# A change to a kernel

A Trainium2 kernel in raw Bass for eight cores. Each change is traced through the code before it is run; then its result is given, and at the end why.

## The inputs

The reference program's inputs, by name, type and shape, before any split over the cores:

~~~text
x: float32 [2, 2048, 512]
ctx_1024: float32 [2, 77, 512]
mask_SxS_ik1: int32 [2048, 2048]
mask_BxS2_ik0: int32 [2, 77]
L0_xattn_q_w: float32 [512, 512]
L0_xattn_q_b: float32 [512]
L0_xattn_k_w: float32 [512, 512]
L0_xattn_k_b: float32 [512]
L0_xattn_v_w: float32 [512, 512]
L0_xattn_v_b: float32 [512]
L0_xattn_o_w: float32 [512, 512]
L0_xattn_o_b: float32 [512]
L0_xattn_cq_w: float32 [512, 512]
L0_xattn_cq_b: float32 [512]
L0_xattn_ck_w: float32 [512, 512]
L0_xattn_ck_b: float32 [512]
L0_xattn_cv_w: float32 [512, 512]
L0_xattn_cv_b: float32 [512]
L0_xattn_co_w: float32 [512, 512]
L0_xattn_co_b: float32 [512]
L0_xattn_lin1_w: float32 [512, 2048]
L0_xattn_lin1_b: float32 [2048]
L0_xattn_lin2_w: float32 [2048, 512]
L0_xattn_lin2_b: float32 [512]
L0_xattn_ln1_g: float32 [512]
L0_xattn_ln1_b: float32 [512]
L0_xattn_ln2_g: float32 [512]
L0_xattn_ln2_b: float32 [512]
L0_xattn_ln3_g: float32 [512]
L0_xattn_ln3_b: float32 [512]
L1_xattn_Wq: float32 [512, 1024]
L1_xattn_bq: float32 [1024]
L1_xattn_Wk: float32 [512, 1024]
L1_xattn_bk: float32 [1024]
L1_xattn_Wv: float32 [512, 1024]
L1_xattn_bv: float32 [1024]
L1_xattn_Wo: float32 [1024, 512]
L1_xattn_bo: float32 [512]
L1_xattn_gamma: float32 [512]
L1_xattn_beta: float32 [512]
~~~

## The kernel

This version passes the check below. Parts that the changes do not touch are left out, as marked.

~~~python
from contextlib import ExitStack
import concourse.bass as bass
from concourse import mybir
F32 = mybir.dt.float32
F32R = mybir.dt.float32r
BF16 = mybir.dt.bfloat16
I32 = mybir.dt.int32
ALU = mybir.AluOpType
ACT = mybir.ActivationFunctionType
AX = mybir.AxisListType
CORES = 8
P = 128
B, S, D = 2, 2048, 512
SHARE = B * S // CORES
PER_BATCH = S // SHARE
T = SHARE // P
KC = D // P
# ... lines 18 to 25 left out
CTX = 77
# ... lines 27 to 34 left out
JH = P // HD0
# ... lines 36 to 42 left out
LAGS = 4, 9, 11, 12, 13, 15, 16
class Banks:
    def __init__(self, psum, ready, read):
        self.psum, self.ready, self.read = psum, ready, read
        self.at, self.fills, self.turn, self.last = {}, [0] * 8, 0, [None] * 8
    def plan(self, names, banks=None, wide=False):
# ... lines 49 to 61 left out
        bank = self.at[name][1]
        self.fills[bank] += 1
        self.last[bank] = bank, self.fills[bank]
    def pair(self, name):
        bank = self.at[name][1]
        return self.psum[:, bank:bank + 2, :]
    def bank(self, name):
        return self.psum[:, self.at[name][1], :]
    def read_of(self, name):
        return self.read[self.at[name][1]]
    def claim(self, pe, name):
        for bank, fills in self.at[name][3]:
            pe.wait_ge(self.read[bank], fills)
        return self.bank(name)
    def made(self, name):
        return self.at[name][0] + 1
    def drained(self, name):
        return self.at[name][2]
# ... lines 80 to 83 left out
class Ring:
    def __init__(self, raw, halves, loaded, hi_done, split):
        self.raw, self.halves, self.loaded, self.hi_done, self.split = raw, halves, loaded, hi_done, split
        self.units, self.index, self.pieces, self.whole = [], {}, {}, [0, 0]
# ... lines 88 to 105 left out
    def load_piece(self, sp, name, piece):
        u, n = self.index[name], KC // len(self.pieces[name])
        c = piece * n
        sp.dma_start(self.raw[u % 2][:, c:c + n, :].rearrange("p c n -> p (c n)"),
                     self.units[u][0][:, c * BANK:(c + n) * BANK]).then_inc(self.pieces[name][piece], 16)
    def split_value(self, s, c):
        return 4 * (s // 2) + c + 1
    def load(self, sp, name):
        u = self.index[name]
        if u >= 2:
            _, s, done, _ = self.units[u - 2]
            if s is None:
                sp.wait_ge(*done)
            else:
                sp.wait_ge(self.split[s % 2], self.split_value(s, 3))
        sp.dma_start(self.raw[u % 2][:, :, :].rearrange("p c n -> p (c n)"), self.units[u][0]).then_inc(
            self.loaded[u % 2], 16)
    def round(self, eng, name, parts=range(KC), copy=False):
        u = self.index[name]
        s = self.units[u][1]
        if 0 in parts and s >= 2:
            eng.wait_ge(*[x for x in self.units if x[1] == s - 2][0][2])
        for c in parts:
            self.arrived(eng, name, c)
            hi, src = self.halves[s % 2][0][:, c, :], self.raw[u % 2][:, c, :]
            if copy:
                eng.tensor_copy(hi, src).then_inc(self.hi_done[s % 2], 1)
            else:
                eng.activation(hi, src, ACT.Copy).then_inc(self.hi_done[s % 2], 1)
    def rest(self, eng, name, parts=range(KC)):
        u = self.index[name]
        s = self.units[u][1]
        for c in parts:
            eng.wait_ge(self.hi_done[s % 2], self.split_value(s, c))
            eng.tensor_tensor(self.halves[s % 2][1][:, c, :], self.raw[u % 2][:, c, :],
                              self.halves[s % 2][0][:, c, :].bitcast(F32), ALU.subtract).then_inc(
                                  self.split[s % 2], 1)
    def wait_split(self, pe, name, c):
        s = self.units[self.index[name]][1]
        pe.wait_ge(self.split[s % 2], self.split_value(s, c))
# ... lines 146 to 154 left out
class Core:
# ... lines 156 to 160 left out
        self.banks = Banks(psum, self.sem("bank_ready"), [self.sem(f"bank{b}_read") for b in range(8)])
    def sem(self, name):
        return self.ctx.enter_context(self.nc.semaphore(name))
    def keep(self, name, shape, dt=F32):
        size = 2 if dt == BF16 else 4
        for n in shape[1:]:
            size *= n
        t = self.nc.alloc_sbuf_tensor_at(name, shape, dt, offset=self.top)
        self.top += -(-size // 32) * 32
        return t
# ... lines 171 to 222 left out
def cross_order(blocks, amid, ahead=0):
    pieces = 2 * blocks
    turn, weigh, product, total, norm, flip, flipped = LAGS
# ... lines 226 to 234 left out
        for (what, part), lag in late:
# ... lines 236 to 244 left out
        self.made = k.sem("constants_made")
# ... lines 246 to 259 left out
    def sync(self, sp):
        sp.dma_start(self.columns[:, :], self.k.a["columns"]).then_inc(self.columns_in, 16)
        sp.dma_start(self.context[:, :, :].rearrange("p c n -> p (c n)"), self.k.a["context_t"]).then_inc(
            self.context_in, 16)
# ... lines 264 to 267 left out
class Choice:
    def __init__(self, k, setup):
        self.k, self.setup = k, setup
        self.mask = [k.at(f"mask{b}", kb, [P, T, KEYS], I32) for b, kb in enumerate((132, 140, 120, 120))]
        self.first = k.at("first_row", 128, [P, WIN], I32)
# ... lines 273 to 279 stand in the diff
        self.seen, self.step = k.sem("mask_seen"), k.sem("choice_step")
    def sync_row(self, sp):
        sp.dma_start(self.row[:, :], self.k.a["mask_first"].unsqueeze(0)).then_inc(self.row_in, 16)
    def sync_first(self, sp):
        sp.dma_start(self.first[:, :], self.k.a["mask_first"].partition_broadcast(P)).then_inc(self.first_in, 16)
    def sync_mask(self, sp, b):
        sp.dma_start(self.mask[b][:, :, :].rearrange("p t n -> p (t n)"),
                     self.k.a["mask_blocks"][b * P:(b + 1) * P, :]).then_inc(self.mask_in[b], 16)
    def vector_bias(self, dve):
        dve.wait_ge(self.row_in, 16)
        dve.tensor_scalar(self.bias[:, :], self.row[:, :], 0.0, -BIG, ALU.not_equal, ALU.mult).then_inc(
            self.bias_made, 1)
    def vector_look(self, dve, b):
        dve.wait_ge(self.mask_in[b], 16)
# ... lines 294 to 306 left out
    def vector_decide(self, dve):
        dve.wait_ge(self.seen, self.SEEN)
        dve.tensor_reduce(self.bad[:, 0:1], self.least[:, 0:NB], AX.X, ALU.min).then_inc(self.step, 1)
        dve.wait_ge(self.step, 1)
        dve.scalar_tensor_tensor(self.bad[:, 1:2], self.bad[:, 0:1], 0.0, self.least[:, NB:NB + 1], ALU.is_equal,
                                 ALU.add).then_inc(self.step, 1)
        dve.wait_ge(self.step, 2)
        dve.scalar_tensor_tensor(self.bad[:, 0:1], self.least[:, NB + 1:NB + 2], 0.0, self.bad[:, 1:2],
                                 ALU.not_equal, ALU.add).then_inc(self.step, 1)
    def tensor(self, pe):
        banks = self.k.banks
        out = banks.claim(pe, "verdict")
        pe.wait_ge(self.setup.made, Setup.MADE)
        pe.wait_ge(self.step, 3)
        pe.matmul(out[0:HD0, 0:2], self.setup.ones[:, :], self.bad[:, :], start=True, stop=True).then_inc(
            banks.ready, 1)
# ... lines 323 to 331 stand in the diff
        self.x_raw = k.at("own_x_t", 84, [P, KC, SHARE])
        self.x = k.halves_at("own_xt", 92, [P, KC, SHARE])
        self.wx_raw = k.at("window_x", 120, [P, KC, WIN])
        self.wx = k.halves_at("window_xt", 108, [P, KC, WIN])
# ... lines 336 to 354 left out
    def sync_v_row(self, sp):
        sp.dma_start(self.v_row[:, :], self.k.a["v_b"].partition_broadcast(P)).then_inc(self.v_row_in, 16)
    def evicted(self, sp, name):
        banks = self.k.banks
        for o in range(KC):
            sp.wait_ge(banks.read_of(f"{name}{o}"), banks.drained(f"{name}{o}"))
# ... lines 361 to 370 left out
    def sync_bias(self, sp, j):
        sp.wait_ge(self.rows_one, 2 * j + 2)
        sp.wait_ge(self.choice.bias_made, 1)
        sp.dma_start(self.keys[96:97, j, :, :].bitcast(F32),
                     self.choice.bias[:, :].unsqueeze(1).to_broadcast([1, KC, WIN])).then_inc(self.stacks_in[j], 16)
# ... lines 376 to 391 left out
    def tensor_q(self, pe):
        self.chunks(pe, "q", "q", self.x, self.x_split)
# ... lines 394 to 401 left out
        last = product(pe, out, [h[:, c, t * P:(t + 1) * P] for h in self.wx], [h[:, c, :] for h in w],
                       c == 0, c == KC - 1)
# ... lines 404 to 419 left out
    def scalar_q(self, act):
        act.wait_ge(self.setup.columns_in, 16)
        for o in range(KC):
            self.scalar_chunk(act, "q", self.q_hi, o)
# ... lines 424 to 438 left out
    def vector_q(self, dve):
        dve.wait_ge(self.setup.columns_in, 16)
        for o in range(KC):
            self.vector_chunk(dve, "q", self.q_hi, o)
# ... lines 443 to 450 left out
    def vector_v(self, dve, t):
        k = self.k
        dve.wait_ge(self.v_row_in, 16)
        dve.wait_ge(k.banks.ready, k.banks.made(f"v{t}"))
        dve.tensor_tensor(self.v[:, t, :], k.banks.bank(f"v{t}"), self.v_row[:, :], ALU.add).then_inc(
            k.banks.read_of(f"v{t}"), 1)
class Context:
    def __init__(self, k, setup, name, heads, hd, k_units, v_units, kb, row_kb, raw_kb):
# ... lines 459 to 463 left out
        self.ng = self.w // P
# ... lines 465 to 467 left out
        self.row = k.at(f"{name}_v_row", row_kb, [CTX, self.w])
        self.row_in = k.sem(f"{name}_v_row_in")
    def sync(self, sp, unit):
        sp.dma_start(self.raw[unit][:, :, :].rearrange("p c n -> p (c n)"), self.k.a["weights"][WEIGHT[unit]]).then_inc(
            self.raw_in[unit], 16)
# ... lines 473 to 478 left out
    def plan_k(self, units=None, banks=None):
        self.k.banks.plan([f"{self.name}_k{u}" for u in units or range(len(self.k_units))], banks)
    def plan_v(self, units=None, banks=None):
        self.k.banks.plan([f"{self.name}_v{u}" for u in units or range(len(self.v_units))], banks)
    def tensor_k(self, pe, units=None):
# ... lines 484 to 498 left out
    def tensor_v(self, pe, units=None):
# ... lines 500 to 507 left out
        last = pe.matmul(out[0:CTX, :], self.setup.context[:, c, :], w[:, c, :], start=c == 0, stop=c == KC - 1)
        if c == KC - 1:
            last.then_inc(k.banks.ready, 1)
    def vector_k(self, dve, units=None):
        banks = self.k.banks
# ... lines 513 to 520 left out
    def vector_v(self, dve):
        banks = self.k.banks
        dve.wait_ge(self.row_in, 16)
        for u in range(len(self.v_units)):
            name = f"{self.name}_v{u}"
            dve.wait_ge(banks.ready, banks.made(name))
            dve.tensor_tensor(self.v[:, u * BANK:(u + 1) * BANK], banks.bank(name)[0:CTX, :],
                              self.row[:, u * BANK:(u + 1) * BANK], ALU.add).then_inc(banks.read_of(name), 1)
class Attention:
    SCALE = float(HD0) ** -0.5
    def __init__(self, k, setup, proj, choice, context):
        self.k, self.setup, self.proj, self.choice, self.context = k, setup, proj, choice, context
        self.weights = [k.at(f"weights{c}", 84 + 8 * c, [P, KC, SHARE]) for c in range(WT)]
        self.both = k.at("weights_added", 108, [P, KC, SHARE])
        self.av, self.sums, self.spread = (
            k.at(n, kb, [P, SHARE]) for n, kb in (("weighed", 78), ("sum_rows", 80), ("inverse_spread", 82)))
# ... lines 537 to 543 left out
        self.hi_done, self.split = k.sem("att_hi"), k.sem("att_split")
        self.out = proj.nat["q"]
        banks = k.banks
        for what, n in attention_order():
# ... lines 548 to 572 left out
        banks, proj, ident = self.k.banks, self.proj, self.setup.ident
        for what, n in attention_order():
# ... lines 575 to 651 left out
        banks = self.k.banks
# ... lines 653 to 662 left out
    def wait_exp(self, eng, n):
        for name in (f"s{n}", f"s{n - 1}"):
            eng.wait_ge(self.k.banks.read_of(name), self.k.banks.drained(name))
    def scalar_rows(self, act, j):
        banks = self.k.banks
# ... lines 668 to 672 left out
    def scalar_send(self, act, j):
        banks = self.k.banks
        act.wait_ge(self.proj.rows_one, 2 * j + 2)
        act.wait_ge(banks.read_of(f"m{j}"), banks.drained(f"m{j}"))
        act.dma_start(self.proj.q[97:98, j, :, :].bitcast(F32).rearrange("a o n -> a (o n)"),
                      self.most_row[j % 2][:, :].bitcast(F32)).then_inc(self.rows_in[j], 16)
    def scalar_av(self, act, j):
        banks = self.k.banks
        act.wait_ge(banks.ready, banks.made(f"av{j}"))
        if j > 0:
            act.wait_ge(banks.read_of(f"i{j - 1}"), banks.drained(f"i{j - 1}"))
        act.activation(self.av[:, :], banks.bank(f"av{j}"), ACT.Copy).then_inc(banks.read_of(f"av{j}"), 1)
    def scalar_sums(self, act, j):
        banks = self.k.banks
# ... lines 687 to 690 left out
    def scalar_hi(self, act, j):
        banks = self.k.banks
# ... lines 693 to 695 left out
        if j < JH - 1:
            act.wait_ge(banks.read_of(f"i{j}"), banks.drained(f"i{j}"))
            act.activation(self.out[0][:, j, :], self.quotient[:, :], ACT.Copy).then_inc(self.hi_done, 1)
            return
        for half in range(2):
            cols = slice(half * SHARE // 2, (half + 1) * SHARE // 2)
            act.wait_ge(banks.read_of(f"i{j}"), banks.drained(f"i{j}") + half)
            act.activation(self.out[0][:, j, cols], self.quotient[:, cols], ACT.Copy).then_inc(self.hi_done, 1)
    def vector_near(self, dve, n):
        banks = self.k.banks
# ... lines 706 to 709 left out
    def vector_invert(self, dve, j):
        banks = self.k.banks
# ... lines 712 to 714 left out
        dve.wait_ge(banks.read_of(f"t{j}"), banks.drained(f"t{j}"))
        dve.tensor_copy(self.spread[:, :].rearrange("p (t o r) -> p t o r", o=KC, r=HD0),
                        self.one[:, :, :].unsqueeze(3).to_broadcast([P, T, KC, HD0])).then_inc(self.repeated, 1)
    def vector_divide(self, dve, j):
        banks = self.k.banks
        dve.wait_ge(banks.ready, banks.made(f"i{j}"))
        dve.wait_ge(banks.read_of(f"av{j}"), banks.drained(f"av{j}"))
        if j > 0:
            dve.wait_ge(self.split, j)
        if j < JH - 1:
            dve.tensor_tensor(self.quotient[:, :], self.av[:, :], banks.bank(f"i{j}"), ALU.mult).then_inc(
# ... lines 726 to 731 left out
    def lo_last(self, dve):
        j = JH - 1
        for half in range(2):
            cols = slice(half * SHARE // 2, (half + 1) * SHARE // 2)
            dve.wait_ge(self.hi_done, j + 1 + half)
            dve.tensor_tensor(self.out[1][:, j, cols], self.quotient[:, cols], self.out[0][:, j, cols].bitcast(F32),
                              ALU.subtract).then_inc(self.split, 1)
    def lo(self, eng, j):
        eng.wait_ge(self.hi_done, j + 1)
        eng.tensor_tensor(self.out[1][:, j, :], self.quotient[:, :], self.out[0][:, j, :].bitcast(F32),
                          ALU.subtract).then_inc(self.split, 1)
    def gpsimd_add(self, pool, j, o):
        banks = self.k.banks
# ... lines 745 to 749 left out
class AllKeys:
    SCALE = Attention.SCALE
    def __init__(self, k, setup, proj):
# ... lines 753 to 761 left out
        self.banks = Banks(k.banks.psum, k.sem("all_ready"), [k.sem(f"all_bank{b}_read") for b in range(8)])
        self.jobs = [("q", 0)] + [("k", b) for b in range(NB)] + [("v", b) for b in range(NB)]
        self.units = [(qt, o, j) for qt in range(T) for o in range(KC) for j in range(JH)]
# ... lines 765 to 768 left out
        self.w_in, self.x_in, self.row_in, self.mask_in = (k.sem(f"all_{n}_in") for n in ("w", "x", "v_row", "mask"))
        self.biased, self.lowest, self.exped, self.inverted, self.normed, self.hi_done = (
            k.sem(f"all_{n}") for n in ("mask_bias_made", "lowest", "exp_done", "inverted", "normed", "hi_done"))
    def sync(self, sp):
        banks, a = self.banks, self.k.a
        sp.dma_start(self.v_row[:, :], a["v_b"].partition_broadcast(P)).then_inc(self.row_in, 16)
        for n, (name, b) in enumerate(self.jobs):
            if n > 0:
                sp.wait_ge(banks.ready, banks.made(f"p{n - 1}3"))
            if b == 0:
                sp.dma_start(self.w[:, :, :].rearrange("p c n -> p (c n)"), a["weights"][WEIGHT[name]]).then_inc(
                    self.w_in, 16)
            src = a["x_t"] if name == "q" else a["x_blocks"][b * P:(b + 1) * P, :]
            sp.dma_start(self.x[:, :, :].rearrange("p c n -> p (c n)"), src).then_inc(self.x_in, 16)
        for t in range(T):
            if t > 0:
                sp.wait_ge(self.biased, t)
            sp.dma_start(self.mask[:, :, :], a["mask_blocks"].rearrange("(b p) n -> p b n", p=P)[
                :, :, t * KEYS:(t + 1) * KEYS]).then_inc(self.mask_in, 16)
    def tensor(self, pe):
        banks, ident = self.banks, self.setup.ident
# ... lines 790 to 800 left out
        for i in range(4):
            pe.wait_ge(banks.read_of(f"p{len(self.jobs) - 1}{i}"), banks.drained(f"p{len(self.jobs) - 1}{i}"))
        for n, (qt, o, j) in enumerate(self.units):
# ... lines 804 to 808 left out
            for b in range(NB):
                out = banks.claim(pe, f"t{n}_{b}")
                pe.wait_ge(self.normed, n + 1)
# ... lines 812 to 815 left out
            out = banks.claim(pe, f"o{n}")
            for b in range(NB):
                pe.wait_ge(banks.read_of(f"t{n}_{b}"), banks.drained(f"t{n}_{b}"))
            h = o * JH + j
            for c in range(S // P):
# ... lines 821 to 826 stand in the diff
            act.wait_ge(self.lowest, n + 1)
            act.activation(self.weights[:, :], self.weights[:, :], ACT.Exp, bias=self.low[:, :], scale=-1.0,
                           accum_out=self.sum[:, :]).then_inc(self.exped, 1)
            rows = slice(o * HD0, (o + 1) * HD0)
            act.wait_ge(banks.ready, banks.made(f"o{n}"))
            act.activation(self.out[0][rows, j, qt * P:(qt + 1) * P], banks.bank(f"o{n}")[rows, 0:P],
                           ACT.Copy).then_inc(self.hi_done, 1)
    def vector(self, dve):
        banks = self.banks
        dve.wait_ge(self.row_in, 16)
# ... lines 837 to 847 left out
        for n, (qt, o, j) in enumerate(self.units):
            if o == 0 and j == 0:
                dve.wait_ge(self.mask_in, 16 * (qt + 1))
# ... lines 851 to 859 left out
            for b in range(NB):
                dve.wait_ge(banks.read_of(f"s{n}_{b}"), banks.drained(f"s{n}_{b}"))
# ... lines 862 to 865 left out
            dve.tensor_scalar(self.weights[:, :], self.weights[:, :], self.inverse[:, :], None, ALU.mult).then_inc(
                self.normed, 1)
            for b in range(NB):
                dve.wait_ge(banks.ready, banks.made(f"t{n}_{b}"))
                dve.tensor_copy(self.weights_t[:, b * KT:(b + 1) * KT, :], banks.bank(f"t{n}_{b}").rearrange(
                    "p (c q) -> p c q", q=P)).then_inc(banks.read_of(f"t{n}_{b}"), 1)
            rows, cols = slice(o * HD0, (o + 1) * HD0), slice(qt * P, (qt + 1) * P)
            dve.wait_ge(self.hi_done, n + 1)
# ... lines 874 to 881 stand in the diff
        self.stats = k.stats
        self.mean_var, self.var_eps, self.rstd = k.mean_var, k.var_eps, k.rstd
        self.rows_in = k.sem(f"{name}_rows_in")
        self.biased, self.stats_done, self.var_done = (
            k.sem(f"{name}_{n}") for n in ("residual_biased", "stats_done", "variance_done"))
        self.rstd_steps, self.gained, self.normed = (
            k.sem(f"{name}_{n}") for n in ("rstd_steps", "gained", "normed"))
        self.hi_done = k.sem(f"{name}_xt_hi")
    def y(self, t):
        return f"{self.name}_y{t}"
# ... lines 892 to 895 left out
        for what, t in self.ENDS:
            self.k.banks.plan([self.y(t) if what == "y" else self.xn(t)])
    def sync_rows(self, sp):
        for row, src in zip(self.rows, ("bias", "gain", "shift")):
            sp.dma_start(row[:, :], self.k.a[f"{self.name}_{src}"].partition_broadcast(P)).then_inc(self.rows_in, 16)
    def pool_bias(self, pool, t, before=None):
# ... lines 902 to 905 left out
    def vector(self, dve, t):
        self.vector_sum(dve, t)
        self.vector_norm(dve, t)
    def vector_sum(self, dve, t):
        banks, x = self.k.banks, self.x[:, t, :]
# ... lines 911 to 913 left out
        dve.wait_ge(banks.read_of(self.y(t)), banks.drained(self.y(t)))
# ... lines 915 to 933 left out
    def turn(self, pe, t):
        banks = self.k.banks
        out = banks.claim(pe, self.xn(t))
        pe.wait_ge(self.normed, t + 1)
# ... lines 938 to 940 left out
    def scalar_turned(self, act, t):
        banks = self.k.banks
        act.wait_ge(banks.ready, banks.made(self.xn(t)))
        act.activation(self.xt[0][:, :, t * P:(t + 1) * P], banks.bank(self.xn(t)).rearrange("p (c q) -> p c q", q=P),
                       ACT.Copy).then_inc(self.hi_done, 1)
    def vector_turned(self, dve, t):
        banks = self.k.banks
        dve.wait_ge(self.hi_done, t + 1)
        dve.tensor_tensor(self.xt[1][:, :, t * P:(t + 1) * P], banks.bank(self.xn(t)).rearrange("p (c q) -> p c q", q=P),
                          self.xt[0][:, :, t * P:(t + 1) * P].bitcast(F32), ALU.subtract).then_inc(
                              banks.read_of(self.xn(t)), 1)
    def vector_all(self, dve):
        for what, t in (("norm", 0), ("norm", 1), ("turned", 0), ("norm", 2), ("turned", 1), ("norm", 3),
                        ("turned", 2), ("turned", 3)):
            if what == "norm":
                self.vector(dve, t)
            else:
                self.vector_turned(dve, t)
    def wait_turned(self, pe, tiles=range(T)):
        banks = self.k.banks
        for t in tiles:
            pe.wait_ge(banks.read_of(self.xn(t)), banks.drained(self.xn(t)))
class Join:
    def __init__(self, k, att, tail):
        self.k, self.att, self.tail = k, att, tail
        tail.plan_ends()
    def tensor(self, pe):
        k, tail = self.k, self.tail
        w = k.ring.of("o")
        pe.wait_ge(self.att.split, JH + 1)
        for what, t in tail.ENDS:
            if what == "x":
                tail.turn(pe, t)
            else:
                out = k.banks.claim(pe, tail.y(t))
                for c in range(KC):
                    if t == 0:
                        k.ring.wait_split(pe, "o", c)
                    last = product(pe, out, [h[:, c, t * P:(t + 1) * P] for h in self.att.out],
                                   [h[:, c, :] for h in w], c == 0, c == KC - 1)
                last.then_inc(k.banks.ready, 1)
class Cross:
    def __init__(self, k, setup, name, heads, hd, context, before, tail, q_units, o_units, q_kb, at, kd_kb, sc_kb,
                 pt_kb, small_kb, mask_kb=None, amid=None, filler=None):
        self.k, self.setup, self.name, self.hd, self.context = k, setup, name, hd, context
        self.before, self.tail, self.q_units, self.o_units, self.masked = before, tail, q_units, o_units, mask_kb is not None
        self.ng, self.hg = heads * hd // P, P // hd
# ... lines 988 to 992 left out
        self.att = at
# ... lines 994 to 999 left out
        self.zeroed, self.kd_hi, self.kd_split = (k.sem(f"{name}_kd_{n}") for n in ("zeroed", "hi", "split"))
        self.q_hi, self.maxed, self.negated, self.inverted, self.weighted, self.att_hi = (
            k.sem(f"{name}_{n}") for n in ("q_hi", "maxed", "negated", "inverted", "weighted", "att_hi"))
        if self.masked:
# ... lines 1004 to 1006 left out
            self.mask_in, self.mask_made = k.sem("context_mask_in"), k.sem("mask_row_made")
    def plan(self):
        banks = self.k.banks
# ... lines 1010 to 1013 left out
        for what, n in self.order():
# ... lines 1015 to 1040 left out
    def scalar_kd(self, act):
        banks = self.k.banks
        act.wait_ge(self.zeroed, 2)
        for u in range(len(self.context.k_units)):
            name = f"{self.context.name}_k{u}"
            act.wait_ge(banks.read_of(name), banks.drained(name))
        for h in range(self.hg):
            (hi, _), src = self.blocks(h)
            act.activation(hi, src, ACT.Copy).then_inc(self.kd_hi, 1)
# ... lines 1050 to 1056 left out
    def vector_mask(self, dve):
        dve.wait_ge(self.mask_in, 16)
        for h in range(4):
            dve.tensor_scalar(self.mask_row[:, h, :], self.mask_i[:, :], 0.0, -BIG, ALU.is_equal,
                              ALU.mult).then_inc(self.mask_made, 1)
# ... lines 1062 to 1074 left out
    def tensor_q(self, pe):
        for o in range(self.ng):
            if o == 2:
                self.before.turn(pe, T - 1)
            self.query(pe, o, 0)
    def tensor(self, pe):
        k, banks, name = self.k, self.k.banks, self.name
# ... lines 1082 to 1085 left out
        for what, n in self.order():
# ... lines 1087 to 1147 left out
    def scalar_q(self, act, o, half):
        banks, name = self.k.banks, f"{self.name}_q{o}_{half}"
        act.wait_ge(banks.ready, banks.made(name))
        col = COLUMN["cq" if self.name == "cross" else "q1"] + o
        cols = slice(half * SHARE // 2, (half + 1) * SHARE // 2)
        act.activation(self.q[0][:, o, cols], banks.bank(name)[:, cols], ACT.Identity,
                       bias=self.setup.columns[:, col:col + 1]).then_inc(self.q_hi, 1)
    def vector_q(self, dve, o, half):
        banks, name = self.k.banks, f"{self.name}_q{o}_{half}"
        dve.wait_ge(self.q_hi, half * self.ng + o + 1)
        col = COLUMN["cq" if self.name == "cross" else "q1"] + o
        cols = slice(half * SHARE // 2, (half + 1) * SHARE // 2)
        dve.scalar_tensor_tensor(self.q[1][:, o, cols], banks.bank(name)[:, cols], self.setup.columns[:, col:col + 1],
                                 self.q[0][:, o, cols].bitcast(F32), ALU.add, ALU.subtract).then_inc(
                                     banks.read_of(name), 1)
    def scalar(self, act):
        banks, name = self.k.banks, self.name
        for what, n in self.order(SCALAR_AHEAD):
# ... lines 1166 to 1193 left out
    def vector(self, dve, between):
        banks, name = self.k.banks, self.name
# ... lines 1196 to 1198 left out
        for what, n in self.order(VECTOR_AHEAD):
# ... lines 1200 to 1222 left out
            elif what == "weigh":
# ... lines 1224 to 1226 left out
                dve.tensor_tensor(self.att[1][:, b * KC:(b + 1) * KC, cols], banks.bank(
                    f"{name}_o{t}{b}").rearrange("p (c q) -> p c q", q=P),
                    self.att[0][:, b * KC:(b + 1) * KC, cols].bitcast(F32), ALU.subtract).then_inc(
# ... lines 1230 to 1245 left out
        for what, n in self.order():
# ... lines 1247 to 1254 left out
class Feed:
    RING = 3
    def __init__(self, k, setup, before, tail):
        self.k, self.setup, self.before, self.tail = k, setup, before, tail
        self.h = k.halves_at("hidden", 62, [P, NF, SHARE])
        self.raw = k.at("hidden_raw", 126, [P, self.RING, SHARE])
        self.hi_done, self.split, self.used = k.sem("hidden_hi"), k.sem("hidden_split"), k.sem("lin2_used")
# ... lines 1262 to 1264 left out
    def tensor_up(self, pe):
        k = self.k
        for f in range(4):
            w = k.ring.of(f"lin1_{f}")
            for first, end in ((0, T // 2), (T // 2, T)) if f == 0 else ((0, T),):
# ... lines 1270 to 1272 left out
                for oo in range(KC):
                    name = f"h{f * KC + oo}"
                    out = k.banks.claim(pe, name) if first == 0 else k.banks.bank(name)
                    for c in range(KC):
                        if oo == 0 and first == 0:
                            k.ring.wait_split(pe, f"lin1_{f}", c)
# ... lines 1279 to 1284 left out
    def tensor_down(self, pe):
        k = self.k
        for f in range(4):
            w = k.ring.of(f"lin2_{f}")
            for t in range(T):
                out = k.banks.claim(pe, self.tail.y(t)) if f == 0 else k.banks.bank(self.tail.y(t))
                for c in range(KC):
                    if t == 0:
                        k.ring.wait_split(pe, f"lin2_{f}", c)
                        pe.wait_ge(self.split, f * KC + c + 1)
# ... lines 1295 to 1302 left out
    def scalar(self, act, f):
        banks = self.k.banks
        for o in range(f * KC, (f + 1) * KC):
            bias = self.setup.columns[:, COLUMN["lin1"] + o:COLUMN["lin1"] + o + 1]
            act.wait_ge(banks.ready, banks.made(f"h{o}"))
            act.activation(self.h[0][:, o, :], banks.bank(f"h{o}"), ACT.Relu, bias=bias).then_inc(self.hi_done, 1)
            if o >= self.RING:
                act.wait_ge(self.split, o - self.RING + 1)
            act.activation(self.raw[:, o % self.RING, :], banks.bank(f"h{o}"), ACT.Relu, bias=bias).then_inc(
                banks.read_of(f"h{o}"), 1)
    def gpsimd(self, pool, between):
        banks = self.k.banks
        for o in range(NF):
            between(o)
            pool.wait_ge(self.hi_done, o + 1)
            pool.wait_ge(banks.read_of(f"h{o}"), banks.drained(f"h{o}"))
            pool.tensor_tensor(self.h[1][:, o, :], self.raw[:, o % self.RING, :], self.h[0][:, o, :].bitcast(F32),
                               ALU.subtract).then_inc(self.split, 1)
def build(nc, a, out):
    with ExitStack() as ctx:
        k = Core(nc, ctx, a, out)
        ready = k.banks.ready
        raw = [k.keep(f"weights_raw{s}", [P, KC, BANK]) for s in range(2)]
        halves = [[k.keep(f"weights_{h}{s}", [P, KC, BANK], F32R) for h in ("hi", "lo")] for s in range(2)]
        k.ring = Ring(raw, halves, *([k.sem(f"unit_{n}{s}") for s in range(2)] for n in ("loaded", "hi", "split")))
# ... lines 1328 to 1332 left out
        k.stream = k.at("stream", 16, [P, T, D])
# ... lines 1334 to 1337 left out
        c1 = Context(k, setup, "c1", H1, HD1, ["k1_0", "k1_1"], ["v1_0", "v1_1"], 30, 0,
                     {"v1_0": 116, "v1_1": 124})
        banks = k.banks
        choice = Choice(k, setup)
        proj = Projections(k, setup, choice)
        att = Attention(k, setup, proj, choice, c0)
        everywhere = AllKeys(k, setup, proj)
        tail1 = Tail(k, setup, "ln1", k.stream, rows0, xt)
        join = Join(k, att, tail1)
        tail2 = Tail(k, setup, "ln2", k.stream, rows1, xt)
        cross = Cross(k, setup, "cross", H0, HD0, c0, tail1, tail2, ["cq"], ["co"], 62, att.out, 78, 88, 98, 114,
# ... lines 1349 to 1351 left out
        tail3 = Tail(k, setup, "ln3", k.stream, rows0, xt)
        feed = Feed(k, setup, tail2, tail3)
        tail4 = Tail(k, setup, "ln4", k.stream, rows1, None)
        second = Cross(k, setup, "second", H1, HD1, c1, tail3, tail4, ["q1_0", "q1_1"], ["o1_0", "o1_1"], 62,
# ... lines 1356 to 1362 left out
        for name, split, done in (
                ("q", 1, until("q3")), ("k", 1, until("k3")), ("v", 1, until(f"v{WT - 1}")), ("o", 1, until(tail1.y(last_tile))), ("cq", 1, until("cross_q3_1")),
                ("k1_0", 0, until("c1_k0")), ("k1_1", 0, until("c1_k1")), ("co", 1, until(tail2.y(last_tile))),
                ("lin1_0", 1, until("h3")),
                *((f"lin1_{f}", 1, until(f"h{4 * f + 3}")) for f in range(1, 4)),
                *((f"lin2_{f}", 1, (feed.used, f + 1) if f < 3 else until(tail3.y(last_tile))) for f in range(4)),
                ("q1_0", 1, until("second_q3_1")), ("q1_1", 1, until("second_q7_1")),
                ("o1_0", 1, until(tail4.y(last_tile))), ("o1_1", 1, until(tail4.y(last_tile)))):
            pieces = [k.sem(f"{name}_piece{c}_in") for c in range({"q": KC, "k": 2}[name])] if name in ("q", "k") else None
            k.ring.add(name, a["weights"][WEIGHT[name]], split, done, pieces)
# ... lines 1373 to 1378 stand in the diff
                for c in range(KC):
                    proj.sync_x(sp, c)
                    ring.load_piece(sp, "q", c)
                proj.sync_wx(sp)
# ... lines 1383 to 1385 left out
                choice.sync_row(sp)
# ... lines 1387 to 1396 left out
                sp.dma_start(c0.row[:, :], a["cv_b"].partition_broadcast(CTX)).then_inc(c0.row_in, 16)
# ... lines 1398 to 1401 left out
                for j in range(2, JH):
                    if j == JH - 1:
                        sp.wait_ge(att.rows_in[0], 16)
# ... lines 1405 to 1413 left out
                choice.sync_mask(sp, 0)
                choice.sync_mask(sp, 1)
                sp.wait_ge(ready, banks.made(f"s{2 * WT * KC - 1}"))
                tail1.sync_rows(sp)
                sp.wait_ge(choice.seen, Choice.COMPARED)
                choice.sync_mask(sp, 2)
                sp.wait_ge(choice.seen, Choice.WINDOW_SEEN)
# ... lines 1421 to 1432 stand in the diff
                    proj.scalar_x(act, c)
                    ring.round(act, "q", (c,))
                proj.scalar_wx(act)
                ring.round(act, "k")
                proj.scalar_q(act)
                ring.round(act, "v")
                proj.scalar_k(act)
                att.scalar_rows(act, 0)
                att.scalar_send(act, 0)
                for s in range(SLOTS):
# ... lines 1443 to 1448 left out
                    if r == 7 and j < JH - 1:
                        att.scalar_rows(act, j + 1)
                        att.scalar_send(act, j + 1)
                    if j > 0 and r == 5:
                        att.scalar_sums(act, j - 1)
                        att.scalar_av(act, j - 1)
                    if j > 1 and r == 1:
                        att.scalar_hi(act, j - 2)
                att.scalar_hi(act, JH - 2)
# ... lines 1458 to 1463 stand in the diff
                    proj.vector_x(dve, c)
                    ring.rest(dve, "q", (c,))
                proj.vector_wx(dve)
                ring.rest(dve, "k")
                choice.vector_bias(dve)
                proj.vector_q(dve)
                ring.rest(dve, "v")
# ... lines 1471 to 1481 left out
                for s in range(SLOTS):
# ... lines 1483 to 1491 left out
                    if s == 28:
                        choice.vector_look(dve, NB - 1)
                        choice.vector_window(dve)
                    if s == 33:
                        choice.vector_differs(dve)
                    if s in (36, 37, 40):
                        choice.vector_look(dve, (36, 37, 40).index(s))
                    if s == 41:
                        choice.vector_decide(dve)
                choice.vector_other(dve)
# ... lines 1502 to 1507 stand in the diff
                for j in range(JH):
                    proj.gpsimd_rows(pool, j)
                for j in range(JH - 1):
                    for o in range(KC):
                        att.gpsimd_add(pool, j, o)
                    if j > 0:
# ... lines 1514 to 1629 stand in the diff
                    tail1.pool_rstd(pool, t)
                for t in range(T - 1):
                    tail2.pool_bias(pool, t, tail1)
                def between(what, n):
                    if what == "score" and n == 2:
                        tail2.pool_bias(pool, T - 1, tail1)
                    if what == "score" and 5 <= n < 9:
                        ring.rest(pool, "co", (n - 5,))
                    if what == "score" and n >= 10 and n % 2 == 0:
                        ring.rest(pool, "lin1_0", ((n - 10) // 2,))
# ... lines 1640 to 1642 left out
                def between(o):
                    if 1 <= o < 1 + T:
                        tail3.pool_bias(pool, o - 1, tail2)
                    if o == 6:
                        second.gpsimd_zero(pool)
                    if o == 12:
                        second.gpsimd_kd(pool)
# ... lines 1650 to 1655 left out
                def between(what, n):
                    if what == "score" and n == 2:
                        tail4.pool_bias(pool, T - 1, tail3)
                    if what == "score" and 4 <= n < 12:
                        ring.rest(pool, f"o1_{n // 4 - 1}", (n % 4,))
# ... lines 1661 to 1664 left out
def kernel(**inputs):
# ... lines 1666 to 1669 left out
    second = {n[9:]: np.asarray(v) for n, v in inputs.items() if n.startswith("L1_xattn_")}
    def rows_first(w):
        return w.reshape(-1, P, w.shape[1]).transpose(1, 0, 2).reshape(P, -1)
    units = []
# ... lines 1674 to 1690 left out
    shared.update(v_b=first["v_b"], cv_b=first["cv_b"], v1_b=second["bv"])
# ... lines 1692 to 1695 left out
        for part, row in zip(("bias", "gain", "shift"), rows):
            shared[f"{name}_{part}"] = row
    x, context = np.asarray(inputs["x"]), np.asarray(inputs["ctx_1024"])
    mask, context_mask = np.asarray(inputs["mask_SxS_ik1"]), np.asarray(inputs["mask_BxS2_ik0"])
    in_maps = []
    for core in range(CORES):
# ... lines 1702 to 1720 left out
~~~

## The check

Each version is built for the chip and then run in the instruction-level simulator with its race detector on. The run must end, and the outputs must be finite and agree with the reference within bounds. A version can fail by a data race, a semaphore race, a deadlock, NaN or inf, wrong values, a read of memory that it has not written, or a refusal by the build. The simulator fills memory that was never written with NaN and refuses most reads of bytes that still belong to an earlier tile. The race detector takes semaphore waits and drains, with what follows from them, as order. Queue order serves between TensorE's matmuls and transposes, except in the row-tile case below; on another engine it does not order a compute instruction's write after an earlier compute instruction's read, whatever the distance. It also counts as data races, when nothing orders them, two engines on one PSUM bank and 32-partition quadrant, reads included; two matmuls from different row tiles of one tiling mode into one bank and quadrant; and two Pool instructions in which different Q7 cores both read or both write the same 16 partitions, the cores being counted from each operand's start partition. A wait on an engine's compute instruction covers its earlier compute instructions. Most reads of SBUF or PSUM bytes last written under another tensor's name are refused, padding included.

## Change 1, to the kernel above

~~~diff
--- before.py
+++ after.py
@@ -273,7 +273,7 @@
         self.differs = k.at("mask_differs", 16, [P, T, WIN])
         self.row, self.bias = k.at("window_row", 78, [1, WIN], I32), k.at("window_bias", 80, [1, WIN])
         self.least, self.bad = k.keep("least_mask", [P, NB + 2]), k.keep("bad", [P, 2])
-        self.other = k.keep("other_mask", [1, 1], I32)
+        self.other = k.keep("fits_other", [1, 2], I32)
         self.mask_in = [k.sem(f"mask{b}_in") for b in range(NB)]
         self.row_in, self.first_in = k.sem("window_row_in"), k.sem("first_row_in")
         self.bias_made = k.sem("window_bias_made")
@@ -323,9 +323,15 @@
     def vector_other(self, dve):
         banks = self.k.banks
         dve.wait_ge(banks.ready, banks.made("verdict"))
-        dve.tensor_scalar(self.other[:, :], banks.bank("verdict")[0:1, 0:1], 0.0, None, ALU.is_gt).then_inc(
+        dve.tensor_scalar(self.other[:, 0:1], banks.bank("verdict")[0:1, 0:1], 0.0, None, ALU.is_le).then_inc(
+            self.step, 1)
+        dve.tensor_scalar(self.other[:, 1:2], banks.bank("verdict")[0:1, 0:1], 0.0, None, ALU.is_gt).then_inc(
             banks.read_of("verdict"), 1)
-        dve.wait_ge(banks.read_of("verdict"), banks.drained("verdict"))
+    def told(self, eng, which):
+        banks = self.k.banks
+        eng.wait_ge(self.step, 4)
+        eng.wait_ge(banks.read_of("verdict"), banks.drained("verdict"))
+        return eng.value_load(self.other[:, which:which + 1], min_val=0, max_val=1)
 class Projections:
     def __init__(self, k, setup, choice):
         self.k, self.setup, self.choice = k, setup, choice
@@ -821,6 +827,9 @@
                 last = pe.matmul(out[o * HD0:(o + 1) * HD0, 0:P], self.v[:, c, h * HD0:(h + 1) * HD0],
                                  self.weights_t[:, c, :], start=c == 0, stop=c == S // P - 1)
             last.then_inc(banks.ready, 1)
+    def wait_done(self, eng):
+        last = f"o{len(self.units) - 1}"
+        eng.wait_ge(self.banks.read_of(last), self.banks.drained(last))
     def scalar(self, act):
         banks = self.banks
         for n, (qt, o, j) in enumerate(self.units):
@@ -874,8 +883,6 @@
             dve.tensor_tensor(self.out[1][rows, j, cols], banks.bank(f"o{n}")[rows, 0:P],
                               self.out[0][rows, j, cols].bitcast(F32), ALU.subtract).then_inc(
                                   banks.read_of(f"o{n}"), 1)
-        last = f"o{len(self.units) - 1}"
-        dve.wait_ge(banks.read_of(last), banks.drained(last))
 class Tail:
     def __init__(self, k, setup, name, stream, rows, xt):
         self.k, self.setup, self.name, self.x, self.rows, self.xt = k, setup, name, stream, rows, xt
@@ -1373,6 +1380,61 @@
         ring = k.ring
         stream_in = k.sem("stream_in")
         stored = k.sem("stored")
+        def tensor_rest(pe):
+            join.tensor(pe)
+            cross.tensor_q(pe)
+            cross.tensor(pe)
+            feed.tensor_up(pe)
+            feed.tensor_down(pe)
+            second.tensor_q(pe)
+            second.tensor(pe)
+        def scalar_rest(act):
+            cross.scalar_kd(act)
+            for t in range(T):
+                tail1.scalar_turned(act, t)
+            for o in range(cross.ng):
+                cross.scalar_q(act, o, 0)
+            cross.scalar(act)
+            tail2.scalar_turned(act, T - 1)
+            ring.round(act, "lin1_1")
+            for f in range(4):
+                feed.scalar(act, f)
+                if f == 2:
+                    second.scalar_kd(act)
+                ring.round(act, f"lin1_{f + 2}" if f < 2 else f"lin2_{f - 2}")
+            ring.round(act, "lin2_2")
+            ring.round(act, "lin2_3")
+            ring.round(act, "q1_0")
+            for t in range(T):
+                if t == 2:
+                    ring.round(act, "q1_1")
+                tail3.scalar_turned(act, t)
+            for o in range(second.ng):
+                second.scalar_q(act, o, 0)
+            second.scalar(act)
+        def vector_rest(dve):
+            tail1.vector_all(dve)
+            for o in range(cross.ng):
+                cross.vector_q(dve, o, 0)
+            def between(what, n):
+                if what == "turn" and 1 <= n < 1 + KC:
+                    ring.round(dve, "co", (n - 1,), copy=True)
+                if what == "turn" and 5 <= n < 13 and n % 2 == 1:
+                    ring.round(dve, "lin1_0", ((n - 5) // 2,), copy=True)
+            cross.vector(dve, between)
+            tail2.vector_turned(dve, T - 2)
+            tail2.vector_turned(dve, T - 1)
+            c1.vector_v(dve)
+            second.vector_mask(dve)
+            for name in ("lin1_2", "lin1_3", "lin2_0", "lin2_1", "lin2_2", "lin2_3", "q1_0"):
+                ring.rest(dve, name)
+            tail3.vector_all(dve)
+            for o in range(second.ng):
+                second.vector_q(dve, o, 0)
+            def between(what, n):
+                if what == "turn" and n < 2 * KC:
+                    ring.round(dve, f"o1_{n // KC}", (n % KC,), copy=True)
+            second.vector(dve, between)
         with nc.Block() as block:
             @block.sync
             def _(sp):
@@ -1421,12 +1483,47 @@
                 sp.dma_start(k.stream[:, :, :], a["x"].rearrange("(t p) n -> p t n", p=P)).then_inc(stream_in, 16)
                 ring.load(sp, "k1_0")
                 ring.load(sp, "k1_1")
+                with sp.If(choice.told(sp, 1)):
+                    sp.wait_ge(att.split, JH + 1)
+                    everywhere.sync(sp)
+                    everywhere.wait_done(sp)
+                sp.wait_ge(ready, banks.made(f"av{JH - 1}"))
+                tail2.sync_rows(sp)
+                for name in ("co", "lin1_0", "lin1_1"):
+                    ring.load(sp, name)
+                    if name == "co":
+                        c1.sync(sp, "v1_0")
+                        c1.sync(sp, "v1_1")
+                sp.wait_ge(tail1.normed, T)
+                tail3.sync_rows(sp)
+                sp.wait_ge(ready, banks.made(tail2.y(T - 1)))
+                sp.dma_start(c1.row[:, :], a["v1_b"].partition_broadcast(CTX)).then_inc(c1.row_in, 16)
+                sp.dma_start(second.mask_i[:, :], a["context_mask"]).then_inc(second.mask_in, 16)
+                for f in range(2, 4):
+                    ring.load(sp, f"lin1_{f}")
+                sp.wait_ge(tail2.normed, T)
+                tail4.sync_rows(sp)
+                for f in range(4):
+                    ring.load(sp, f"lin2_{f}")
+                for name in ("q1_0", "q1_1", "o1_0", "o1_1"):
+                    ring.load(sp, name)
+                for t in range(T):
+                    sp.wait_ge(tail4.normed, t + 1)
+                    sp.dma_start(out[t * P:(t + 1) * P, :], k.stream[:, t, :]).then_inc(stored, 16)
+                sp.wait_ge(stored, 16 * T)
             @block.tensor
             def _(pe):
                 setup.tensor_warm(pe)
                 proj.tensor_q(pe)
                 proj.tensor_k(pe)
                 att.tensor(pe)
+                with pe.If(choice.told(pe, 0)):
+                    tensor_rest(pe)
+                with pe.Else():
+                    pe.wait_ge(att.split, JH + 1)
+                    everywhere.tensor(pe)
+                    everywhere.wait_done(pe)
+                    tensor_rest(pe)
             @block.scalar
             def _(act):
                 for c in range(KC):
@@ -1458,6 +1555,13 @@
                 att.scalar_sums(act, JH - 1)
                 att.scalar_av(act, JH - 1)
                 att.scalar_hi(act, JH - 1)
+                with act.If(choice.told(act, 0)):
+                    scalar_rest(act)
+                with act.Else():
+                    act.wait_ge(att.split, JH + 1)
+                    everywhere.scalar(act)
+                    everywhere.wait_done(act)
+                    scalar_rest(act)
             @block.vector
             def _(dve):
                 for c in range(KC):
@@ -1502,6 +1606,13 @@
                 att.vector_invert(dve, JH - 1)
                 att.vector_divide(dve, JH - 1)
                 att.lo_last(dve)
+                with dve.If(choice.told(dve, 0)):
+                    vector_rest(dve)
+                with dve.Else():
+                    dve.wait_ge(att.split, JH + 1)
+                    everywhere.vector(dve)
+                    everywhere.wait_done(dve)
+                    vector_rest(dve)
             @block.gpsimd
             def _(pool):
                 setup.gpsimd(pool)
@@ -1514,116 +1625,13 @@
                         att.lo(pool, j - 1)
                 ring.rest(pool, "o")
                 ring.rest(pool, "cq")
+                att.lo(pool, JH - 2)
                 pool.wait_ge(stream_in, 16)
                 for t in range(T):
                     tail1.pool_bias(pool, t)
-                att.lo(pool, JH - 2)
-        other = nc.values_load(choice.other[:, :], min_val=0, max_val=1)
-        with nc.If(other):
-            with nc.Block() as block:
-                @block.sync
-                def _(sp):
-                    everywhere.sync(sp)
-                @block.tensor
-                def _(pe):
-                    everywhere.tensor(pe)
-                @block.scalar
-                def _(act):
-                    everywhere.scalar(act)
-                @block.vector
-                def _(dve):
-                    everywhere.vector(dve)
-        with nc.Else():
-            with nc.Block() as block:
-                @block.gpsimd
-                def _(pool):
-                    pool.wait_ge(att.split, JH + 1)
-        with nc.Block() as block:
-            @block.sync
-            def _(sp):
-                tail2.sync_rows(sp)
-                for name in ("co", "lin1_0", "lin1_1"):
-                    ring.load(sp, name)
-                    if name == "co":
-                        c1.sync(sp, "v1_0")
-                        c1.sync(sp, "v1_1")
-                sp.wait_ge(tail1.normed, T)
-                tail3.sync_rows(sp)
-                sp.wait_ge(ready, banks.made(tail2.y(T - 1)))
-                sp.dma_start(c1.row[:, :], a["v1_b"].partition_broadcast(CTX)).then_inc(c1.row_in, 16)
-                sp.dma_start(second.mask_i[:, :], a["context_mask"]).then_inc(second.mask_in, 16)
-                for f in range(2, 4):
-                    ring.load(sp, f"lin1_{f}")
-                sp.wait_ge(tail2.normed, T)
-                tail4.sync_rows(sp)
-                for f in range(4):
-                    ring.load(sp, f"lin2_{f}")
-                for name in ("q1_0", "q1_1", "o1_0", "o1_1"):
-                    ring.load(sp, name)
-                for t in range(T):
-                    sp.wait_ge(tail4.normed, t + 1)
-                    sp.dma_start(out[t * P:(t + 1) * P, :], k.stream[:, t, :]).then_inc(stored, 16)
-                sp.wait_ge(stored, 16 * T)
-            @block.tensor
-            def _(pe):
-                join.tensor(pe)
-                cross.tensor_q(pe)
-                cross.tensor(pe)
-                feed.tensor_up(pe)
-                feed.tensor_down(pe)
-                second.tensor_q(pe)
-                second.tensor(pe)
-            @block.scalar
-            def _(act):
-                cross.scalar_kd(act)
-                for t in range(T):
-                    tail1.scalar_turned(act, t)
-                for o in range(cross.ng):
-                    cross.scalar_q(act, o, 0)
-                cross.scalar(act)
-                tail2.scalar_turned(act, T - 1)
-                ring.round(act, "lin1_1")
-                for f in range(4):
-                    feed.scalar(act, f)
-                    if f == 2:
-                        second.scalar_kd(act)
-                    ring.round(act, f"lin1_{f + 2}" if f < 2 else f"lin2_{f - 2}")
-                ring.round(act, "lin2_2")
-                ring.round(act, "lin2_3")
-                ring.round(act, "q1_0")
-                for t in range(T):
-                    if t == 2:
-                        ring.round(act, "q1_1")
-                    tail3.scalar_turned(act, t)
-                for o in range(second.ng):
-                    second.scalar_q(act, o, 0)
-                second.scalar(act)
-            @block.vector
-            def _(dve):
-                tail1.vector_all(dve)
-                for o in range(cross.ng):
-                    cross.vector_q(dve, o, 0)
-                def between(what, n):
-                    if what == "turn" and 1 <= n < 1 + KC:
-                        ring.round(dve, "co", (n - 1,), copy=True)
-                    if what == "turn" and 5 <= n < 13 and n % 2 == 1:
-                        ring.round(dve, "lin1_0", ((n - 5) // 2,), copy=True)
-                cross.vector(dve, between)
-                tail2.vector_turned(dve, T - 2)
-                tail2.vector_turned(dve, T - 1)
-                c1.vector_v(dve)
-                second.vector_mask(dve)
-                for name in ("lin1_2", "lin1_3", "lin2_0", "lin2_1", "lin2_2", "lin2_3", "q1_0"):
-                    ring.rest(dve, name)
-                tail3.vector_all(dve)
-                for o in range(second.ng):
-                    second.vector_q(dve, o, 0)
-                def between(what, n):
-                    if what == "turn" and n < 2 * KC:
-                        ring.round(dve, f"o1_{n // KC}", (n % KC,), copy=True)
-                second.vector(dve, between)
-            @block.gpsimd
-            def _(pool):
+                with pool.If(choice.told(pool, 1)):
+                    everywhere.wait_done(pool)
+                pool.wait_ge(att.split, JH + 1)
                 cross.gpsimd_zero(pool)
                 cross.gpsimd_kd(pool)
                 for t in range(T):
~~~

### Trace

1. Diff in order.
 - `self.other` is renamed `fits_other` and grows from [1,1] to [1,2] I32.
 - `vector_other` writes column 0 (`is_le`, increments `step`) and column 1 (`is_gt`, increments the verdict bank's read semaphore). The wait behind them goes.
 - `told` is new: two waits, then `value_load` on the calling engine.
 - `AllKeys.wait_done` is new, and the wait at the end of `AllKeys.vector` goes.
 - `tensor_rest`, `scalar_rest` and `vector_rest` hold the former third block's bodies.
 - SP gets an If for `everywhere.sync`, then `wait_ge(ready, made(av3))`, then its old third-block body.
 - PE, ACT and DVE get If/Else. In the Else: the split wait, `everywhere`, `wait_done`, the rest.
 - Pool: `att.lo(pool, JH - 2)` moves ahead of `stream_in`, then comes an If with `wait_done`, then the split wait.
 - The three blocks become one, so the joins between blocks vanish.

2. Size and legality of `fits_other`. `keep` rounds to 32 bytes: 4 bytes gave 32, 8 bytes give 32, so `top` is unchanged. Both `tensor_scalar` instructions are DVE with one PSUM input and a 4-byte SBUF output. That is legal.

3. Does every reader of `fits_other` see written bytes? `step` takes 1, 2, 3 in `vector_decide`, then 4 from the column 0 write. PE's verdict matmul needs only 3. `told` waits `step` >= 4 and the verdict bank's `drained`, so both columns have landed under the same name. The last increment on that bank belongs to the column 1 write, so a later claim of the bank also has the first read behind it. DVE waits for its own writes too, through the same `told`.

4. Do the engines agree on the branch? PE, ACT and DVE load column 0 (`<= 0`); SP and Pool load column 1 (`> 0`). For a finite verdict these are complements: 0 gives (1,0), a positive value gives (0,1). SP and Pool add work only in the other case; PE, ACT and DVE do the same in Else. The polarity is consistent.

5. Can `told` deadlock? DVE issues `vector_other` after its slot loop and before `vector_invert(JH - 1)`. It needs the verdict matmul, which waits for `step` 3, not 4. SP issues the stream load before `told`; Pool's `stream_in` wait comes before its own. No engine's `told` feeds back into the verdict.

6. `att.split` counts. HD0 = 32 follows from `rows = o * HD0` over four o filling 128 partitions, so JH = 4. Pool gives lo(0), lo(1), lo(2), which is 3; `lo_last` gives 2; total 5 = JH + 1. `vector_divide(3)` waits split >= 3, which needs Pool's lo(2). That waits `hi_done` >= 3 from `scalar_hi(2)`. Moving lo(2) before the stream wait takes its dependency on `stream_in` away, and the order of the increments stays fixed by that chain.

7. What does split >= 5 cover? The last increment is DVE's second half of `lo_last`, behind `hi_done` 5 (ACT's last attention instruction). The third split covers Pool through lo(2), with its `ring.rest` of "o" and "cq". PE's attention products are behind `made(i3)`. So this wait replaces the block join for the compute engines, except Pool's `tail1.pool_bias`.

8. First writers on each engine in the `<= 0` case.
 - PE: `join.tensor` waits split >= 5 before any claim.
 - Pool: `pool.wait_ge(att.split, JH + 1)` stands before `gpsimd_zero`.
 - ACT: `scalar_kd` waits `zeroed` 2, hence Pool's split wait, before writing the kd halves. `scalar_turned` waits a PE product issued after join.
 - DVE: `vector_sum` waits y(t), and y comes from PE after split 5. The instructions ahead of that wait are left out, so not every DVE access can be checked.

9. Other case, entry. PE, ACT, DVE and SP each wait split >= 5 before `everywhere`. AllKeys has its own bank semaphores on the same PSUM; its first claims have no earlier fill of its own to wait for, so old readers must be gone. Divide's reads of i3 are behind split, and the verdict read is behind `told`. Could Pool's `tail1.pool_bias`, now possibly concurrent with AllKeys, clash? It works on `k.stream` and the bias row. The biased stream had to survive AllKeys in the passing order, so AllKeys likely does not write the stream. The bias row's place is not printed.

10. Other case, exit. `wait_done` waits the last `o` bank's final read, DVE's last AllKeys instruction. It follows `hi_done` n+1 from ACT, which follows PE's `made(o)`. Input DMAs were consumed by waits. SP, Pool, PE, ACT and DVE all pass it before later work, and this replaces the removed DVE tail wait.

11. SP is the one engine without a split wait in the `<= 0` case. After `told` it waits `made(av3)` and loads rows1; then it loads "co", which waits `c1_k0` done, and writes c1's raw at 116 to 124 and 124 to 132 KiB. Who still uses those?
 - Masks 2 and 3 at 120 and `first_row` at 128: their DVE looks precede `vector_other`, so `told` covers them.
 - `weights0..2` fill 84 to 108 and `weights_added` 108 to 116, which only touches 116.
 - `weighed`, `sum_rows` and `inverse_spread` sit at 78 to 84, outside.
 - The projection's halves at 108 and raw at 120 were consumed long before av3.
 The places of `quotient`, `most_row`, `one` and rows1 are left out. `quotient` stays live until `lo_last`, after av3. Were rows1 over `quotient`, this would be a data race, but no printed line puts it there.

12. The ring under the new schedule. "co" is unit 7, so its slot was held by unit 5, `k1_0`, with s None: it waits `c1_k0` done. "lin1_0" waits `c1_k1`. "lin1_1" waits the split of "co", made in cross by DVE and Pool, neither of which needs SP beyond what SP issued earlier. No cycle.

13. Emitting the rest bodies twice. `claim`, `made`, `drained`, `round`, `rest` and `wait_split` as printed read Python tables and change none, so the two copies carry the same semaphore values, and only one copy runs. `ring.of` is left out. The Trainium skill does not say how an engine's own If/Else builds.

14. Weighing. The branch value, split count, PSUM handover and AllKeys exit all close. The riskiest new access is SP's early DMA of rows1, closed for the masks by `told` and for PE's weighed operands by `made(av3)`; unprinted tiles such as `quotient` keep some risk of a data race. A build refusal over the per-engine branches is second. The forecast is that the version passes.

Verdict before the run: it passes the check (chance of passing: 71 in 100).

### Result

The version passed the check. It also gave the right result on a Trainium2 chip.

## Why change 1 passed

A near version failed with a data race:

~~~text
RaceCondition: Single-core race (core 0)
WRITE(cross_kd_hi_151) without proper synchronization with prior op READ(sum_rows_125) which is PE instruction #398, but this WRITE is only synchronized with PE instructions through #397.
Prior Instruction I-976 :  PE Matmult wait:S[bank3_read]>=2 out=[dt.float32@psum_set+3584:[[4096, 128], [1, 128]]] in=[dt.float32@ident_71_set:[[128, 128], [1, 128]], dt.float32@sum_rows_125_set:[[512, 128], [1, 128]]] start_tensor_calc=True stop_tensor_calc=True is_transpose=True tile_size=(128, 128) tile_position=(0, 0) 
[cut]
~~~

From that version to this one:

~~~diff
--- before.py
+++ after.py
@@ -1632,5 +1632,5 @@
                 with pool.If(choice.told(pool, 1)):
                     everywhere.wait_done(pool)
-                pool.wait_ge(ready, banks.made(f"av{JH - 1}"))
+                pool.wait_ge(att.split, JH + 1)
                 cross.gpsimd_zero(pool)
                 cross.gpsimd_kd(pool)
~~~

The place most easily broken is Pool's entry to cross attention, where no block join now stands. `Attention` keeps `sum_rows` at 80 KiB, and `Cross` is given 78 as its `kd_kb`, so cross K tiles are written around those bytes.

The near version waited there only for `banks.made(f"av{JH - 1}")`. Its message reports a write of `cross_kd_hi_151` ordered with PE instructions through #397, while #398, a transpose by `ident_71`, reads `sum_rows_125`. So the transpose comes after the PE instruction which that wait covers. The message does not name the writer; likely it is `cross.gpsimd_zero(pool)`, the next line.

`pool.wait_ge(att.split, JH + 1)` closes this. Value 5 needs both halves of `lo_last`. They need `hi_done` 4 and 5, hence ACT's reads of the quotient after i3. `vector_divide` for j = 3 waits `banks.made(f"i{j}")`, and PE can make i3 only after the sum transpose: `vector_invert` waits `banks.drained(f"t{j}")` before it writes `spread`. A wait on a later PE instruction covers earlier ones.

The rule that a write needs a wait or drain, or what follows from them, behind earlier reads of the same bytes on another engine comes from the check's description and the message. In the kernel before the change, the Else block's same split wait and the block boundaries stood before `gpsimd_zero`.

The trace in hindsight. The forecast was right. Steps 7 and 8 decided it: "PE's attention products are behind `made(i3)`", and Pool's split wait stands before `gpsimd_zero`. They never state the overlap that makes it matter, `kd_kb` 78 against `sum_rows` at 80, and step 14 ranks SP's DMAs as riskiest instead.

Step 11 is false in "SP is the one engine without a split wait": in the `<= 0` arm ACT and DVE have none of their own either; step 8 itself orders them indirectly, through `zeroed` and y(t).

Steps 8, 9, 11 and 13 left doubts on omitted lines: DVE before its y wait, the bias row, `quotient` and rows1, `ring.of` and the builder's branches. The pass settles them for what the check ran; whether its data took the AllKeys arm is not printed.

To carry over. When block joins are replaced by semaphore waits, take each engine's first write into reused SBUF and check that its wait covers the last reader of the old tile, such as a transpose issued after the product that the wait names.
